# A change to a kernel

A Trainium2 kernel in raw Bass. Each change is traced through the code before it is run; then its result is given, and at the end why.

## The inputs

The reference program's inputs, by name, type and shape:

~~~text
x: float32 [4, 512, 512]
ctx_2048: float32 [4, 512, 512]
mask_BxS2_bk0: bool [4, 512]
L0_attn_q_w: float32 [512, 512]
L0_attn_q_b: float32 [512]
L0_attn_kv_w: float32 [1024, 512]
L0_attn_kv_b: float32 [1024]
L0_attn_o_w: float32 [512, 512]
L0_xattn_gamma: float32 []
L0_ffn_w_gate: float32 [2048, 512]
L0_ffn_w_up: float32 [2048, 512]
L0_ffn_w_down: float32 [512, 2048]
L1_attn_Wqkv: float32 [512, 1536]
L1_attn_bqkv: float32 [1536]
L1_attn_Wo: float32 [512, 512]
L1_attn_bo: float32 [512]
L1_ffn_gate_up_packed: int32 [2816, 64]
L1_ffn_gate_up_scales: float16 [4, 2816]
L1_ffn_down_packed: int32 [512, 176]
L1_ffn_down_scales: float16 [11, 512]
~~~

## The kernel

This version passes the check below. Parts that the changes do not touch are left out, as marked.

~~~python
from contextlib import ExitStack
import concourse.bass as bass
import numpy as np
from concourse import mybir
F32 = mybir.dt.float32
F32R = mybir.dt.float32r
BF16 = mybir.dt.bfloat16
F16 = mybir.dt.float16
I32 = mybir.dt.int32
U32 = mybir.dt.uint32
U8 = mybir.dt.uint8
U16 = mybir.dt.uint16
# ... lines 13 to 15 left out
P = 128
B, S, D = 4, 512, 512
# ... lines 18 to 21 left out
ROUND = 1.5 * 2.0 ** 23
PASSES = ((0, 0), (0, 1), (1, 0))
class Memory:
    def __init__(self, nc, tiles, names, stage):
        self.nc, self.tiles, self.names, self.stage, self.sems = nc, tiles, names, stage, []
    def sbuf(self, name, shape, dt=F32, side="left"):
        return self.tiles.enter_context(self.nc.sbuf_tensor(f"{self.stage}_{name}", shape, dt, side=side))
    def sem(self, name):
        self.sems.append(self.names.enter_context(self.nc.semaphore(f"{self.stage}_{name}")))
        return self.sems[-1]
# ... lines 32 to 38 left out
        for sem in self.sems:
            eng.sem_clear(sem)
class NormTiles:
    def __init__(self, nc, ctx, n):
# ... lines 43 to 45 left out
        self.rstd = ctx.enter_context(nc.sbuf_tensor(f"norm{n}_rstd", [P, NT], F32))
# ... lines 47 to 51 left out
def split_matmuls(pe, bank, lhs, rhs, tiles, before=None):
# ... lines 53 to 60 left out
    for sem, value in waits:
# ... lines 62 to 64 left out
def wait_tile(eng, sem, b, t, per=1, k=None):
# ... lines 66 to 75 left out
class Norm:
# ... lines 77 to 79 left out
        self.power_set, self.summed, self.measured, self.averaged, self.var_ready, self.rstd_ready, self.normed = (
            m.sem(n) for n in ("power_set", "summed", "measured", "averaged", "var_ready", "rstd_ready", "normed"))
# ... lines 82 to 91 left out
    def scale(self, dve, b, tiles=range(NT)):
# ... lines 93 to 99 left out
class TileNorm:
# ... lines 101 to 103 left out
        self.power_set, self.summed, self.measured, self.averaged, self.var_ready, self.rstd_ready, self.normed = (
            m.sem(n) for n in ("power_set", "summed", "measured", "averaged", "var_ready", "rstd_ready", "normed"))
# ... lines 106 to 126 left out
    def shift(self, pool, b, t):
        if not there(b, t):
            return
        i = t % NT
        wait_tile(pool, self.rstd_ready, b, t)
        pool.tensor_scalar(self.var[:, i:i + 1], self.mean_var[:, i, 0:1], self.rstd[:, i:i + 1], -1.0, ALU.mult,
                           ALU.mult).then_inc(self.shift_ready, 1)
    def scale_by_act(self, act, b, t):
# ... lines 135 to 138 left out
        act.activation(self.tile(b, t), self.tile(b, t), ACT.Identity, bias=self.var[:, i:i + 1],
                       scale=self.rstd[:, i:i + 1]).then_inc(self.normed, 1)
    def scale(self, dve, b, t):
# ... lines 142 to 149 left out
def rope_attention(nc, block, names, pairs, x_in, xT_in, qk_wT, v_w, o_wT, qk_bias, qk_bias_turned, v_bias, cos, sin, X, norm_tiles, banks, ident):
    NQ = 2 * NF
    with ExitStack() as ctx:
# ... lines 153 to 156 left out
        bias = m.sbuf("bias", [P, NQ])
# ... lines 158 to 169 left out
        neg = m.sbuf("neg", [P, NT])
        total = m.sbuf("total", [P, NT])
# ... lines 172 to 244 left out
        def _(pool):
            def add(b, o):
# ... lines 247 to 252 left out
                pool.tensor_tensor(qk[:, o % 2], rot[:, o % 2, 0], rot[:, o % 2, 1], ALU.add).then_inc(qk_summed, 1)
# ... lines 254 to 268 left out
        def _(act):
            act.dma_start(columns(w_raw[0], 0), columns(rows(qk_wT[0]), 0)).then_inc(q_loaded[0], 16)
            def x_highs(b, tiles=range(NF)):
                for f in tiles:
# ... lines 273 to 275 left out
                    act.activation(xT[:, 0, f], x_raw[b][:, f], ACT.Copy).then_inc(x_high, 1)
            def w_highs(o):
                w, c = divmod(o, NF)
                act.wait_ge((q_loaded, k_loaded)[w][c], 16)
                act.activation(columns(wT[:, 0, :, w], c), columns(w_raw[w], c), ACT.Copy).then_inc(w_high, 1)
            def qk_highs(b, o):
# ... lines 282 to 284 left out
                act.activation(qkT[:, 0, o], qk[:, o % 2], ACT.Copy).then_inc(qk_high, 1)
            def p_highs(b, t):
                act.wait_ge(p_turned, b * NT + t + 1)
                act.activation(pT[:, 0, t], banks[t][:], ACT.Copy).then_inc(p_high, 1)
# ... lines 289 to 293 left out
            for b in range(B):
# ... lines 295 to 298 left out
                if b == 0:
                    for e in range(NF):
                        act.wait_ge(fold_ready, e + 1)
                        act.activation(fold[:, 0, e], bank("fold", 0, e)[:], ACT.Copy).then_inc(fold_high, 1)
                    act.wait_ge(bias_ready, 1)
                    act.activation(fold_bias[:], bank("bias", 0, 0)[:], ACT.Copy).then_inc(bias_kept, 1)
                for t in range(NT):
                    act.wait_ge(v_biased, b * NT + t + 1)
                    act.activation(v[:, 0, t], v32[:, t % 2], ACT.Copy).then_inc(v_high, 1)
                if b + 1 < B:
                    x_highs(b + 1)
                for t in range(NT):
                    act.wait_ge(neg_ready, b * NT + t + 1)
                    act.activation(probs[:, t], bank("scores", b, t)[:], ACT.Exp, bias=neg[:, t:t + 1],
                                   accum_out=total[:, t:t + 1]).then_inc(probs_ready, 1)
# ... lines 314 to 321 left out
        def _(dve):
# ... lines 323 to 332 left out
            def rotate(b, o):
# ... lines 334 to 337 left out
                dve.scalar_tensor_tensor(out=r[:, 0], in0=source[:], scalar=bias[:, o:o + 1], in1=cosT[:, w],
                                         op0=ALU.add, op1=ALU.mult)
                for half in range(2):
                    to = slice(64 * half, 64 * half + 64)
                    at = slice(64 - 64 * half, 128 - 64 * half)
                    rotated = dve.scalar_tensor_tensor(out=r[to, 1], in0=source[at, :], scalar=bias_turned[to, o:o + 1],
                                                       in1=sinT[to, w], op0=ALU.add, op1=ALU.mult)
# ... lines 345 to 353 left out
            for b in range(B):
# ... lines 355 to 368 left out
                for t in range(NT):
# ... lines 370 to 372 left out
                    dve.tensor_tensor(v32[:, t % 2], bank("v", b, t)[:], fold_bias[:], ALU.add).then_inc(v_biased, 1)
                    dve.wait_ge(v_high, b * NT + t + 1)
                    dve.tensor_tensor(v[:, 1, t], v32[:, t % 2], v[:, 0, t].bitcast(F32), ALU.subtract).then_inc(v_low, 1)
                    if b:
                        norm.scale(dve, b - 1, (t,))
                for t in range(NT):
                    dve.wait_ge(scores_ready, b * NT + t + 1)
                    dve.tensor_reduce(neg[:, t:t + 1], bank("scores", b, t)[:], AX, ALU.max, negate=True).then_inc(neg_ready, 1)
# ... lines 381 to 391 left out
                dve.reciprocal(inverse[:], total[:]).then_inc(inverted, 1)
                dve.wait_ge(inverted, b + 1)
                dve.wait_ge(x_loaded[b], 16)
                for t in range(NT):
                    dve.wait_ge(out_ready, b * NT + t + 1)
                    dve.scalar_tensor_tensor(out=X[:, b, t, :], in0=bank("out", b, t)[:], scalar=inverse[:, t:t + 1],
                                             in1=X[:, b, t, :], op0=ALU.mult, op1=ALU.add).then_inc(norm.summed, 1)
        @block.tensor
        def _(pe):
# ... lines 401 to 438 left out
            to = take("bias", 0, 0)
# ... lines 440 to 467 left out
        return Past(norm, names, m.sems)
class TernaryWeights:
# ... lines 470 to 475 stand in the diff
        self.first = m.sbuf("first", [P, self.CHUNK], BF16, side="right")
        self.sums = m.sbuf("sums", [P, 3, 8], side="right")
        self.sums2 = m.sbuf("sums2", [P, 3], side="right")
        self.mean = m.sbuf("mean", [P, 3], side="right")
# ... lines 480 to 487 stand in the diff
        self.homes = [self.first[:]] + halves[:7]
    def load(self, sp, n, sources):
        w, c = divmod(n, 4)
        columns = rows(sources[w])[:, :, c * D:(c + 1) * D] if w < 2 else rows(sources[w])[:, 4 * c:4 * c + 4]
        sp.dma_start(self.chunks[n].rearrange("p (k n) -> p k n", k=4), columns).then_inc(self.loaded[n], 16)
    def sum(self, act, n, half, junk=None):
        w, c = divmod(n, 4)
        junk = self.first[:].bitcast(F32) if junk is None else junk
        act.wait_ge(self.loaded[n], 16)
        act.wait_ge(self.summed, 2 * n + half)
        act.activation(junk, self.chunks[n][:, half * 1024:half * 1024 + 1024], ACT.Abs,
                       accum_out=self.sums[:, w, 2 * c + half:2 * c + half + 1]).then_inc(self.summed, 1)
    def total(self, dve, of, n):
        dve.wait_ge(self.summed, 8 * of.stop)
        dve.tensor_reduce(self.sums2[:, of], self.sums[:, of], AX, ALU.add).then_inc(self.totals, 1)
    def means(self, dve, of, bank, n):
        dve.wait_ge(self.spread, n)
# ... lines 505 to 519 stand in the diff
    SCALE = 64 ** -0.5
    def __init__(self, nc, names, ctx_in, X):
        m = self.m = Memory(nc, None, names, "pairs")
# ... lines 523 to 533 left out
    def load(self, sp, g):
        b, pair = divmod(g, NT)
        for half in range(2):
            for h in range(2):
                to, at = slice(64 * half, 64 * half + 64), slice(64 * h, 64 * h + 64)
                sp.dma_start(self.xd[to, g % 2, h], self.X[at, b, pair, :]).then_inc(self.loaded[g % 2], 16)
                sp.dma_start(self.cd[to, g % 2, h],
                             self.ctx_in[b, pair * P + 64 * h:pair * P + 64 * h + 64]).then_inc(self.loaded[g % 2], 16)
# ... lines 542 to 559 left out
def head_attention(nc, block, names, past, pairs, start, ctxT_in, gamma_in, w_ternary, weights, X, norm_tiles, banks, ident):
    DH, NH = 64, 2
    TILES = NH * NF
    PAIRS = B * NT
# ... lines 564 to 576 stand in the diff
        xS, cH, cL = pairs.xS, pairs.cH, pairs.cL
        cT = m.sbuf("cT", [P, 2, NF, S])
        probs = m.sbuf("probs", [P, 4, D])
        pT = m.sbuf("pT", [P, 2, NH, NF, D])
        neg = m.sbuf("neg", [P, 2, TILES])
        total = m.sbuf("total", [P, 2, TILES])
        inverse = m.sbuf("inverse", [P, 2, TILES])
        spread = m.sbuf("spread", [P, 2, D])
# ... lines 585 to 590 stand in the diff
        scores_ready, neg_ready, probs_ready, p_turned, kept_by_act, kept_by_dve = (
            m.sem(n) for n in ("scores_ready", "neg_ready", "probs_ready", "p_turned", "kept_by_act", "kept_by_dve"))
        inverted, o_ready, spread_ready, spread_kept, scaled = (
            m.sem(n) for n in ("inverted", "o_ready", "spread_ready", "spread_kept", "scaled"))
        def kept(n):
            g, k = divmod(n, TILES)
            before = sum(j in BY_ACT for j in range(k))
# ... lines 598 to 605 left out
        def _(sp):
            past.over(sp)
            sp.dma_start(gamma[:], gamma_in.to_broadcast([P, 1])).then_inc(gamma_loaded, 16)
            for g in range(PAIRS):
                b, pair = divmod(g, NT)
                if g >= 2:
# ... lines 612 to 614 left out
                    pairs.load(sp, g)
# ... lines 616 to 620 left out
                    sp.dma_start(cT[:, b % 2], rows(ctxT_in[b])).then_inc(cT_loaded[b % 2], 16)
                if FIRST_LOAD <= g < FIRST_LOAD + 8:
# ... lines 623 to 630 stand in the diff
            past.over(pool)
            pool.memset(weights.ones[:], 1.0).then_inc(weights.ones_set, 1)
            pool.wait_ge(norm.power_set, 1)
            def add(g):
                b, pair = divmod(g, NT)
                pool.wait_ge(scaled, g + 1)
                pool.tensor_tensor(X[:, b, pair, :], part[:, g % 2], X[:, b, pair, :], ALU.add).then_inc(norm.summed, 1)
            for g in range(PAIRS + 1):
# ... lines 639 to 643 left out
                if g:
                    add(g - 1)
# ... lines 646 to 651 stand in the diff
            for n in range(ALL + TILES + 1):
                g, k = divmod(n, TILES)
                t = n - LAG
                if 0 <= t < ALL and t % TILES in BY_ACT:
# ... lines 656 to 659 left out
                    act.activation(to, source, ACT.Copy).then_inc(kept_by_act, 1)
                if n < ALL:
# ... lines 662 to 664 left out
                    act.activation(probs[:, n % 4], banks[n % 3][:], ACT.Exp, bias=neg[:, g % 2, k:k + 1],
                                   accum_out=total[:, g % 2, k:k + 1]).then_inc(probs_ready, 1)
                if k == 0 and g >= 2:
                    j = g - 2
                    act.wait_ge(spread_ready, j + 1)
                    if j >= 2:
                        act.wait_ge(scaled, j - 1)
# ... lines 672 to 681 stand in the diff
            norm.constants(dve)
            for n in range((PAIRS + 1) * TILES + 2):
                g, k = divmod(n, TILES)
                if (g, k) in PAST_STATISTICS_AT:
                    past.norm.statistics(dve, B - 1, PAST_STATISTICS_AT.index((g, k)))
# ... lines 687 to 690 left out
                if (g, k) in PAST_SCALE_AT:
                    past.norm.scale(dve, B - 1, (PAST_SCALE_AT.index((g, k)),))
                if n < ALL:
                    dve.wait_ge(scores_ready, n + 1)
                    dve.tensor_reduce(neg[:, g % 2, k:k + 1], banks[n % 3][:], AX, ALU.max, negate=True).then_inc(neg_ready, 1)
                t = n - LAG
                if 0 <= t < ALL and t % TILES not in BY_ACT:
# ... lines 698 to 702 left out
                if k == 2 and 1 <= g <= PAIRS:
# ... lines 704 to 707 left out
                    dve.reciprocal(inverse[:, j % 2], total[:, j % 2]).then_inc(inverted, 1)
                if k == 1 and 2 <= g <= PAIRS + 1:
# ... lines 710 to 712 left out
                    if j >= 2:
                        dve.wait_ge(norm.summed, j - 1)
                    dve.tensor_tensor(part[:, j % 2], banks[5 + j % 2][:], spread[:, j % 2], ALU.mult).then_inc(scaled, 1)
                if k == 3 and 2 <= g <= PAIRS:
                    norm.statistics(dve, 0, g - 2)
                if k == 4 and 4 <= g <= PAIRS:
                    norm.scale(dve, 0, g - 4)
                if (g, k) == (PAIRS, 5):
# ... lines 721 to 736 stand in the diff
                g, k = divmod(n, TILES)
                h, q = divmod(k, NF)
                if n < ALL:
# ... lines 740 to 747 left out
                if g == MEANS and k == 3:
                    pe.wait_ge(weights.ones_set, 1)
                    pe.wait_ge(weights.totals, 1)
                    pe.wait_ge(spread_kept, g - 1)
                    pe.matmul(banks[7][:, 0:2], weights.ones[:], weights.sums2[:, 0:2], start=True,
                              stop=True).then_inc(weights.spread, 1)
                t = n - LAG
                if 0 <= t < ALL:
                    pe.wait_ge(probs_ready, t + 1)
                    if t >= 2:
                        pe.wait_ge(*kept(t - 2))
# ... lines 759 to 762 left out
                if g >= 1 and k in (4, 6):
                    j, f0 = g - 1, k - 4
                    b, pair = divmod(j, NT)
                    if f0 == 0:
                        pe.wait_ge(cT_loaded[b % 2], 16 * (b // 2 + 1))
                        pe.wait_ge(*kept(j * TILES + 5))
                        pe.wait_ge(*kept(j * TILES + 7))
                        if j >= 2:
                            pe.wait_ge(scaled, j - 1)
                    for f in (f0, f0 + 1):
                        for hh in range(NH):
                            at = slice(DH * hh, DH * hh + DH)
                            last = pe.matmul(banks[5 + j % 2][at, :], cT[:, b % 2, f, pair * P + DH * hh:pair * P + DH * hh + DH],
                                             pT[:, j % 2, hh, f], start=f == 0, stop=f == NF - 1)
                    if f0 == 2:
# ... lines 778 to 782 left out
                        if g == MEANS:
                            pe.wait_ge(weights.measured, 1)
                        for qq in range(NF):
                            for hh in range(NH):
                                at = slice(DH * hh, DH * hh + DH)
# ... lines 788 to 792 left out
class TernaryStart:
# ... lines 794 to 796 left out
    def __init__(self, nc, names, weights, hadamard, X, banks, ident):
# ... lines 798 to 800 left out
        self.weights, self.hadamard, self.X, self.banks, self.ident = weights, hadamard, X, banks, ident
# ... lines 802 to 805 left out
        self.peak, self.step_x, self.rate = (self.place(n, [P, NT], F32, 32) for n in ("peak", "step_x", "rate"))
        self.steps = self.place("steps", [P, NT, 2], F32, 32)
        self.had_loaded, self.eye_ready = m.sem("had_loaded"), m.sem("eye_ready")
        self.peaked, self.stepped, self.rated, self.q_shifted, self.q_ready, self.q_turned, self.qT_ready = (
            m.sem(n) for n in ("peaked", "stepped", "rated", "q_shifted", "q_ready", "q_turned", "qT_ready"))
# ... lines 811 to 817 left out
    def quantized(self, dve, t):
        i = slice(t % NT, t % NT + 1)
# ... lines 820 to 826 left out
        dve.reciprocal(self.rate[:, i], self.step_x[:, i]).then_inc(self.rated, 1)
        dve.tensor_scalar(self.steps[:, t % NT], self.weights.mean[:, 0:2], self.step_x[:, i], None, ALU.mult)
        dve.wait_ge(self.rated, t + 1)
        dve.tensor_scalar(self.q32[:], x, self.rate[:, i], ROUND, ALU.mult, ALU.add).then_inc(self.q_shifted, 1)
# ... lines 831 to 833 left out
        dve.tensor_scalar(self.q[:, t % 2], self.q32[:], ROUND + self.QB - 1, ROUND, ALU.min,
# ... lines 835 to 842 left out
    def keep_q(self, act, t, bank=None):
        act.wait_ge(self.q_turned, t + 1)
        source = (self.banks[5][:] if bank is None else bank).bitcast(BF16)
        act.activation(self.qT[:, t % 2].rearrange("p f n -> p (f n)"), source[:, 0:D], ACT.Copy).then_inc(self.qT_ready, 1)
class CausalStart:
    DH, GH = 32, 4
    SCALE = DH ** -0.5
# ... lines 850 to 853 left out
    def __init__(self, nc, names, begin, top, gpsimd_copies, wqkv, qk_bias, X, banks, ident):
        m = self.m = Memory(nc, None, names, "causal_start")
        self.nc, self.begin, self.end, self.top, self.bottom = nc, begin, begin, top, top
        self.wqkv, self.qk_bias, self.X, self.banks, self.ident = wqkv, qk_bias, X, banks, ident
# ... lines 858 to 862 left out
        self.bias, self.extra = self.left("bias", [P, 2 * NF]), self.left("extra", [P, NT * GH])
        self.mask, self.lowest = self.left("mask", [P, P], I32), self.left("lowest", [P, 1])
        self.neg, self.total = self.left("neg", [P, 2, NT * GH]), self.left("total", [P, 2, NT * GH])
# ... lines 866 to 872 left out
        self.bias_loaded, self.warmed, self.masks, self.scaled_bias = (
            m.sem(n) for n in ("bias_loaded", "warmed", "masks", "scaled_bias"))
# ... lines 875 to 893 left out
    def load_bias(self, sp):
        sp.dma_start(self.bias[:], self.qk_bias).then_inc(self.bias_loaded, 16)
    def w_highs(self, act, n):
        w, c = self.PIECES[n]
        act.wait_ge(self.w_loaded[n], 16)
        act.activation(self.piece(self.wH, w, c), self.piece(self.raw, w, c), ACT.Copy,
                       scale=self.SCALE if w == 0 else 1.0).then_inc(self.w_high, 1)
# ... lines 901 to 910 left out
    def wait_split(self, pe, w, c):
        if w == 0:
            pe.wait_ge(self.q_low, c + 1)
        else:
            pe.wait_ge(self.kv_low, self.BY_GPSIMD.index((w, c)) + 1)
    def warm(self, act):
        act.wait_ge(self.bias_loaded, 16)
        act.activation(self.extra[:, 0:1], self.bias[:, 0:1], ACT.Exp).then_inc(self.warmed, 1)
    def scale_bias(self, dve):
        dve.wait_ge(self.warmed, 1)
        dve.tensor_scalar(self.bias[:, 0:NF], self.bias[:, 0:NF], self.SCALE, None, ALU.mult).then_inc(self.scaled_bias, 1)
    def turn_x(self, pe, f):
        transpose_tiles(pe, self.banks[f], self.X[:, 0][:, :, f * P:(f + 1) * P], self.ident).then_inc(self.x_turned, 1)
    def x_highs(self, act, f):
        act.wait_ge(self.x_turned, f + 1)
        act.activation(self.xT[:, 0, f], self.banks[f][:], ACT.Copy).then_inc(self.x_high, 1)
# ... lines 927 to 929 left out
    def project(self, pe, j):
        self.wait_split(pe, j, 0)
        pe.wait_ge(self.x_low, NF)
        w, at = (self.wH, self.wL), slice(j * D, j * D + P)
        split_matmuls(pe, self.banks[j][:], lambda a, k: w[a][:, k, at], lambda c, k: self.xT[:, c, k], NF).then_inc(self.qk_ready, 1)
    def column(self, G, j):
        return self.bias[:, j * NF + G % NF:j * NF + G % NF + 1]
    def high(self, act, G, j, bank):
# ... lines 938 to 943 left out
        act.activation(self.qk[:, j, 0], bank[:], ACT.Identity, bias=self.column(G, j)).then_inc(self.qk_high, 1)
    def low(self, dve, G, j, bank):
        dve.wait_ge(self.qk_high, 2 * G + j + 1)
        dve.scalar_tensor_tensor(out=self.qk[:, j, 1], in0=bank[:], scalar=self.column(G, j),
                                 in1=self.qk[:, j, 0].bitcast(F32), op0=ALU.add, op1=ALU.subtract).then_inc(self.qk_low, 1)
# ... lines 949 to 964 left out
def ternary_ffn(nc, block, names, past, start, then, w_ternary, weights, X, norm_tiles, banks, ident):
    FF = 4 * D
    NA = FF // P
    CH = FF // D
# ... lines 969 to 972 left out
    with ExitStack() as ctx:
# ... lines 974 to 991 left out
        down_home = [w_down[:, 4 * c:4 * c + 4].rearrange("p k n -> p (k n)") for c in range(CH)]
# ... lines 993 to 1000 left out
        def butterflies(eng, src, dst, h):
            s, d = halves(src, h), halves(dst, h)
            eng.tensor_tensor(d[:, :, 0], s[:, :, 0], s[:, :, 1], ALU.add)
# ... lines 1004 to 1025 left out
        def emptied(kind, t, i):
            return {"yT": (yT_ready, 2 * t + i + 1), "zT": (zT_ready, CH * t + i + 1), "y": (y_kept, CH * t + i + 1),
                    "qT": (qT_ready, t + 1)}[kind]
# ... lines 1029 to 1037 stand in the diff
                then.load_weights(sp, n)
            sp.wait_ge(z_ready, CH * TILES)
            then.load_bias(sp)
# ... lines 1041 to 1043 left out
        def _(pool):
            past.over(pool)
            for t in range(TILES):
# ... lines 1047 to 1055 left out
                norm.shift(pool, 0, t - 3)
# ... lines 1057 to 1061 left out
                then.stack(pool, 0, j, 1)
            for t in (LAST - 2, LAST - 1):
                norm.root(pool, 0, t)
# ... lines 1065 to 1076 stand in the diff
                act.activation(silu[:, c % 2], banks[c % 2][:], ACT.Silu, scale=steps[:, t % NT, 0:1]).then_inc(silu_ready, 1)
                if (t, c) in SUM_AT:
                    n, half = divmod(SUM_AT.index((t, c)), 2)
                    weights.sum(act, 8 + n, half, y[:, 0:1024])
            def keep_yT(t):
                if not tile(t):
                    return
                for g in range(2):
# ... lines 1085 to 1087 left out
                    act.activation(yT_of(t)[:, 8 * g:8 * g + 8].rearrange("p a n -> p (a n)"),
                                   bank("yT", t, g)[:].bitcast(BF16), ACT.Copy).then_inc(yT_ready, 1)
            def keep_zT(t):
                if not tile(t):
                    return
                for g in range(CH):
# ... lines 1094 to 1096 left out
                    act.activation(zT[:, 4 * g:4 * g + 4].rearrange("p a n -> p (a n)"), bank("zT", t, g)[:],
                                   ACT.Copy).then_inc(zT_ready, 1)
            def keep_y(t):
                if not tile(t):
                    return
                for c in range(CH):
# ... lines 1103 to 1105 left out
                    act.activation(y_of(t)[:, c * D:(c + 1) * D], bank("y", t, c)[:], ACT.Copy).then_inc(y_kept, 1)
            def shift_y(t):
                if not tile(t):
                    return
                act.wait_ge(y_rated, t + 1)
                act.activation(y_of(t), y_of(t), ACT.Copy, scale=rate_y[:, t % NT:t % NT + 1], bias=ROUND).then_inc(y_shifted, 1)
# ... lines 1112 to 1120 stand in the diff
                if tile(t + 1) and t >= 0:
                    n = t + 1
# ... lines 1123 to 1131 stand in the diff
                shift_y(t - 2)
            for t in range(-1, TILES):
                step(t)
# ... lines 1135 to 1151 left out
        def _(dve):
# ... lines 1153 to 1157 left out
            def round_weights(n):
                weights.shift(dve, n)
                weights.clip(dve, n)
# ... lines 1161 to 1182 left out
            def peaks(t):
                if not tile(t):
                    return
                i = slice(t % NT, t % NT + 1)
# ... lines 1187 to 1192 left out
                if t == 0:
                    dve.wait_ge(weights.measured, 2)
                dve.tensor_scalar(down_step[:, i], step_y[:, i], weights.mean[:, 2:3], NORMAL, ALU.mult, ALU.mult)
            def add_down(t):
# ... lines 1197 to 1200 left out
                dve.scalar_tensor_tensor(out=x, in0=banks[4][:], scalar=down_step[:, t % NT:t % NT + 1], in1=x,
                                         op0=ALU.mult, op1=ALU.add).then_inc(norm.summed, 1)
            def round_y(t):
# ... lines 1204 to 1207 left out
                    dve.wait_ge(y_turned, 2 * t)
                dve.tensor_scalar(yq[:], y_of(t), ROUND + QB - 1, ROUND, ALU.min, ALU.subtract).then_inc(yq_ready, 1)
# ... lines 1210 to 1239 stand in the diff
                    then.x_lows(dve, 0)
                    then.x_lows(dve, 1)
                    round_y(t - 2)
# ... lines 1243 to 1270 left out
        def _(pe):
# ... lines 1272 to 1277 left out
            def gate_up(t, c):
                if not tile(t):
                    return
                n = CH * t + c
                if c == 0:
                    pe.wait_ge(qT_ready, t + 1)
                for to, w, ready, freed in ((banks[c % 2], gate, gate_ready, silu_ready), (banks[2 + c % 2], up, up_ready, z_ready)):
                    if n >= 2:
                        pe.wait_ge(freed, n - 1)
                    if t == 0:
                        pe.wait_ge(weights.kept, (CH if w is up else 0) + c + 1)
                    for k in range(NF):
                        last = pe.matmul(to[:], qT[:, t % 2, k], w[c][:, k], start=k == 0, stop=k == NF - 1)
                    last.then_inc(ready, 1)
            def turn_y(t):
                if not tile(t):
                    return
                pe.wait_ge(yq_ready, t + 1)
                for g in range(2):
                    to = take("yT", t, g).bitcast(BF16)
                    for a in range(8):
                        last = pe.transpose(to[:, a * P:(a + 1) * P], yq[:, (8 * g + a) * P:(8 * g + a + 1) * P], eye16[:])
                    last.then_inc(y_turned, 1)
            def turn_z(t):
                if not tile(t):
                    return
                pe.wait_ge(butterfly, 3 * (t + 1))
                for g in range(CH):
                    to = take("zT", t, g)
                    for k in range(4):
                        last = pe.transpose(to[:, k * P:(k + 1) * P], z2[:, t % 2, (4 * g + k) * P:(4 * g + k + 1) * P], ident)
                    last.then_inc(z_turned, 1)
# ... lines 1310 to 1318 left out
            def down(t):
                if not tile(t):
# ... lines 1321 to 1344 stand in the diff
                    start.turn_q(pe, t + 1, take("qT", t + 1, 0))
                if t == LAST:
# ... lines 1347 to 1355 left out
            turn_y(LAST - 2)
            turn_z(LAST - 1)
            down(LAST - 2)
            products(LAST - 1)
            turn_z(LAST)
            then.project(pe, 0)
            products(LAST)
            turn_y(LAST - 1)
            then.project(pe, 1)
            down(LAST - 1)
            turn_y(LAST)
            down(LAST)
        return Past(norm, names, m.sems)
def causal_attention(nc, block, names, past, first, start, v_bias, wo, bo_row, later, own_head, X, norm_tiles, banks, ident):
# ... lines 1370 to 1389 left out
    with ExitStack() as ctx:
# ... lines 1391 to 1393 left out
        mask, lowest, neg, total, weight = first.mask, first.lowest, first.neg, first.total, first.weight
# ... lines 1395 to 1403 left out
        spread = m.sbuf("spread", [P, S])
# ... lines 1405 to 1407 left out
        bo = spread[:]
# ... lines 1409 to 1424 left out
        later_tiles = slice(0, LATER)
# ... lines 1426 to 1433 left out
        def exps_done(n):
            G, k = divmod(n, STEPS)
            return G * NT * GH + sum(HEADS[:k + 1])
        def unit_kept(n):
            G, u = divmod(n, NU)
            first = sum(one in BY_ACT for one in range(u))
# ... lines 1440 to 1442 left out
        def tile(n):
# ... lines 1444 to 1447 left out
            return view, i, h, heads, slice(i * GH + h, i * GH + h + heads)
# ... lines 1449 to 1454 left out
        def _(sp):
# ... lines 1456 to 1468 left out
            start.load(sp)
        @block.gpsimd
        def _(pool):
# ... lines 1472 to 1482 left out
            for G in range(1, GROUPS + 1):
# ... lines 1484 to 1486 left out
                if G % NF in (2, 0):
# ... lines 1488 to 1493 left out
                    for t in (0, 1) if G % NF else (2, 3):
                        pool.tensor_tensor(X[:, past_b, t, :], X[:, past_b, t, :], o_bias[:], ALU.add).then_inc(biased, 1)
# ... lines 1496 to 1499 left out
        def _(act):
            past.over(act)
            def x_highs(b, f, bank):
                act.wait_ge(x_turned, b * NF + f + 1)
                act.activation(xT[:, 0, f], banks[bank][:], ACT.Copy).then_inc(x_high, 1)
            def keep(G, u):
                act.wait_ge(p_turned, G * NU + u + 1)
                act.wait_ge(values_done, G)
                i, j = UNITS[u]
                act.activation(pT[:, ROW[j] + i - j].rearrange("p h t -> p (h t)"), banks[3 + (G * NU + u) % 2][:],
                               ACT.Copy).then_inc(kept_by_act, 1)
            def keep_v(b, t):
                act.wait_ge(v_ready, b * NT + t + 1)
                act.wait_ge(values_done, b * NF)
                act.activation(v[:, t], banks[6 + t % 2][:], ACT.Copy).then_inc(v_kept, 1)
            def exps(n):
# ... lines 1516 to 1522 left out
                for one in range(heads):
                    at = columns.start + one
                    act.activation(probs_of(i)[:, h + one], view[:, one], ACT.Exp, bias=neg[:, G % 2, at:at + 1],
                                   accum_out=total[:, G % 2, at:at + 1]).then_inc(probs_ready, 1)
            def own_weights(G):
                act.wait_ge(*((counted, G) if G else (counts, NT + 1)))
                act.activation(own_columns, by_tile(neg[:, G % 2, later_tiles]), ACT.Exp,
                               bias=lowest[:, 0:1]).then_inc(weights_ready, 1)
            def keep_spread(G):
# ... lines 1532 to 1534 left out
                act.activation(spread[:], banks[7][:], ACT.Copy).then_inc(spread_kept, 1)
            for n in range(GROUPS * STEPS + 10):
                G, k = divmod(n, STEPS)
                b, g = divmod(G, NF)
                for u in BY_ACT:
                    if (k - TURN[u] - 1) % STEPS == 0 and 0 <= (n - TURN[u] - 1) // STEPS < GROUPS:
                        keep((n - TURN[u] - 1) // STEPS, u)
# ... lines 1542 to 1558 left out
        def _(dve):
# ... lines 1560 to 1564 left out
            def keep(G, u):
                dve.wait_ge(p_turned, G * NU + u + 1)
                dve.wait_ge(values_done, G)
                i, j = UNITS[u]
                dve.tensor_copy(pT[:, ROW[j] + i - j].rearrange("p h t -> p (h t)"),
                                banks[3 + (G * NU + u) % 2][:]).then_inc(kept_by_dve, 1)
            def tops(n):
# ... lines 1572 to 1581 left out
                if i == NT - 1:
                    dve.tensor_reduce(neg[:, G % 2, columns], view, AX, ALU.max, negate=True).then_inc(neg_ready, 1)
                else:
                    dve.tensor_reduce(neg[:, G % 2, columns], view, AX, ALU.max, negate=True).then_inc(tops_ready, 1)
# ... lines 1586 to 1588 left out
            def invert(G):
# ... lines 1590 to 1597 left out
                dve.tensor_tensor(old[:, later_tiles], old[:, later_tiles], extra[:, later_tiles],
                                  ALU.add).then_inc(wholed, 1)
# ... lines 1600 to 1846 left out
class Fp4Weights:
# ... lines 1848 to 1857 left out
        self.shift = m.sbuf("shift", [P, 1], I32)
# ... lines 1859 to 1864 left out
    def load(self, sp, i, gu_packed):
        words = gu_packed.rearrange("(g j) i c -> j g i c", g=self.NG)
        if i >= self.ROOM:
            sp.wait_ge(self.packed, i - self.ROOM + 1)
        for nibble in range(4):
            sp.dma_start(self.raw[32 * nibble:32 * nibble + 32, :, i % self.ROOM],
                         words[:, :, i]).then_inc(self.loaded[i % self.ROOM], 16)
# ... lines 1872 to 1898 left out
class MemoryStart:
    def __init__(self, nc, names, ctx_in, ctxT_in, mask_in, X, banks, ident):
        m = self.m = Memory(nc, None, names, "start")
        self.ctx_in, self.ctxT_in, self.mask_in, self.X, self.banks, self.ident = ctx_in, ctxT_in, mask_in, X, banks, ident
# ... lines 1903 to 1925 left out
    def load(self, sp):
        for k in range(NF):
            self.key_piece(sp, 0, k)
        self.load_mask(sp, 0)
        for k in range(NT):
            self.value_piece(sp, 0, k)
# ... lines 1932 to 1943 left out
def memory_attention(nc, block, names, past, start, weights, then, fp4_in, X, norm_tiles, banks, ident):
    SCALE = D ** -0.5
# ... lines 1946 to 1952 left out
    with ExitStack() as stack:
# ... lines 1954 to 1964 left out
        neg = m.sbuf("neg", [P, NT])
        total = m.sbuf("total", [P, NT])
# ... lines 1967 to 2104 left out
        def _(dve):
# ... lines 2106 to 2136 left out
            def add(s):
# ... lines 2138 to 2230 left out
class Fp4Start:
# ... lines 2232 to 2235 left out
        self.weights, self.d_packed, self.d_scales, self.banks, self.ident = weights, d_packed, d_scales, banks, ident
# ... lines 2237 to 2248 left out
    def load(self, sp):
        sp.dma_start(self.d_raw[:], self.d_packed).then_inc(self.d_loaded, 16)
        sp.dma_start(self.d_scale[:], self.d_scales.to_broadcast([4, 32, 5, D])).then_inc(self.ds_loaded, 16)
# ... lines 2252 to 2262 left out
def fp4_ffn(nc, block, names, past, start, weights, out, X, norm_tiles, banks, ident):
# ... lines 2264 to 2269 left out
    with ExitStack() as stack:
# ... lines 2271 to 2297 left out
        def scale(n, g, half):
# ... lines 2299 to 2403 left out
        def _(dve):
# ... lines 2405 to 2453 left out
            def add(k):
# ... lines 2455 to 2511 left out
        def _(pe):
# ... lines 2513 to 2528 left out
            def gate_up(n, half):
                b, i = divmod(n, NI)
                for g in range(NG):
                    if half:
                        pe.wait_ge(*((gate_odd, 2 * n + g // 2 + 1) if g % 2 else (gate_even, 2 * n + g // 2 + 1)))
                    elif i:
                        up_emptied(n - 1, g)
                    else:
                        pe.wait_ge(x_high, NG * b + g + 1)
                        pe.wait_ge(x_low, NG * b + g + 1)
                        if n == 0 and g == 2:
                            past.over(pe)
                    sums(n, g, half, (gate_ready, up_ready)[half])
# ... lines 2542 to 2581 left out
def decoder_kernel(nc, ins, out):
    with ExitStack() as ctx:
# ... lines 2584 to 2586 left out
        banks = [ctx.enter_context(nc.psum_tensor(f"bank{n}", [P, 512], F32)) for n in range(8)]
# ... lines 2588 to 2590 left out
        with nc.Block() as block:
# ... lines 2592 to 2608 left out
            with ExitStack() as shared:
# ... lines 2610 to 2612 left out
                w_ternary = (i["w_gate"], i["w_up"], i["w_down"])
# ... lines 2614 to 2703 left out
~~~

## The check

Each version is built for the chip and then run in the instruction-level simulator with its race detector on. The run must end, and the outputs must be finite and agree with the reference within bounds. A version can fail by a data race, a semaphore race, a deadlock, NaN or inf, wrong values, a read of memory that it has not written, or a refusal by the build. The simulator fills memory that was never written with NaN and refuses most reads of bytes that still belong to an earlier tile.

## Change 1, to the kernel above

~~~diff
--- before.py
+++ after.py
@@ -470,6 +470,8 @@
     FF = 4 * D
     CHUNK = FF
     EPS = 1e-5
+    SHIFT_BY_ACT = (0, 1, 2, 10, 11)
+    CLIP_BY_POOL = (3, 4, 5, 6, 7)
     def __init__(self, nc, ctx, names):
         m = self.m = Memory(nc, ctx, names, "weights")
         self.raw = [m.sbuf(f"raw{w}", [P, 4, self.CHUNK], side="right") for w in range(2)]
@@ -480,8 +482,10 @@
         self.rate = m.sbuf("rate", [P, 3], side="right")
         self.ones = m.sbuf("ones", [P, P], side="right")
         self.loaded = [m.sem(f"loaded_{n}") for n in range(12)]
-        self.ones_set, self.summed, self.totals, self.spread, self.measured, self.rated, self.shifted, self.clipped, self.kept = (
-            m.sem(n) for n in ("ones_set", "summed", "totals", "spread", "measured", "rated", "shifted", "clipped", "kept"))
+        self.ones_set, self.summed, self.totals, self.spread, self.measured, self.rated, self.kept = (
+            m.sem(n) for n in ("ones_set", "summed", "totals", "spread", "measured", "rated", "kept"))
+        self.shifted_by_act, self.shifted_by_dve, self.clipped_by_pool, self.clipped_by_dve = (
+            m.sem(n) for n in ("shifted_by_act", "shifted_by_dve", "clipped_by_pool", "clipped_by_dve"))
         raw = [self.raw[n // 4][:, n % 4] for n in range(8)]
         self.chunks = raw + [raw[n] for n in (2, 3, 6, 7)]
         halves = [raw[n].bitcast(BF16)[:, h * self.CHUNK:(h + 1) * self.CHUNK] for n in (0, 1, 4, 5) for h in range(2)]
@@ -505,15 +509,30 @@
         dve.tensor_scalar(self.mean[:, of], bank, 1.0 / float(self.FF * D), self.EPS, ALU.mult, ALU.max).then_inc(self.measured, 1)
         dve.wait_ge(self.measured, n)
         dve.reciprocal(self.rate[:, of], self.mean[:, of]).then_inc(self.rated, 1)
+    def shifted(self, n):
+        if n in self.SHIFT_BY_ACT:
+            return self.shifted_by_act, self.SHIFT_BY_ACT.index(n) + 1
+        return self.shifted_by_dve, n + 1 - sum(k < n for k in self.SHIFT_BY_ACT)
+    def clipped(self, n):
+        if n in self.CLIP_BY_POOL:
+            return self.clipped_by_pool, self.CLIP_BY_POOL.index(n) + 1
+        return self.clipped_by_dve, n + 1 - sum(k < n for k in self.CLIP_BY_POOL)
     def shift(self, dve, n):
         dve.wait_ge(self.rated, n // 8 + 1)
         dve.tensor_scalar(self.chunks[n], self.chunks[n], self.rate[:, n // 4:n // 4 + 1], ROUND, ALU.mult,
-                          ALU.add).then_inc(self.shifted, 1)
+                          ALU.add).then_inc(self.shifted_by_dve, 1)
+    def shift_by_act(self, act, n):
+        act.wait_ge(self.rated, n // 8 + 1)
+        act.activation(self.chunks[n], self.chunks[n], ACT.Copy, scale=self.rate[:, n // 4:n // 4 + 1],
+                       bias=ROUND).then_inc(self.shifted_by_act, 1)
     def clip(self, dve, n):
-        dve.wait_ge(self.shifted, n + 1)
-        dve.tensor_scalar(self.chunks[n], self.chunks[n], ROUND + 1, ROUND - 1, ALU.min, ALU.max).then_inc(self.clipped, 1)
+        dve.wait_ge(*self.shifted(n))
+        dve.tensor_scalar(self.chunks[n], self.chunks[n], ROUND + 1, ROUND - 1, ALU.min, ALU.max).then_inc(self.clipped_by_dve, 1)
+    def clip_by_pool(self, pool, n):
+        pool.wait_ge(*self.shifted(n))
+        pool.tensor_scalar(self.chunks[n], self.chunks[n], ROUND + 1, ROUND - 1, ALU.min, ALU.max).then_inc(self.clipped_by_pool, 1)
     def keep(self, act, n, home=None):
-        act.wait_ge(self.clipped, n + 1)
+        act.wait_ge(*self.clipped(n))
         act.wait_ge(self.kept, n)
         act.activation(self.homes[n] if home is None else home, self.chunks[n], ACT.Copy, bias=-ROUND).then_inc(self.kept, 1)
 class HeadPairs:
@@ -564,13 +583,15 @@
     ALL = PAIRS * TILES
     LAG = 3
     BY_ACT = (1, 3, 4, 6, 7)
-    FIRST_LOAD, FIRST_SUM, MEANS = 1, 3, 13
+    FIRST_LOAD, FIRST_SUM, MEANS = 1, 3, 11
     PAST_STATISTICS_AT = ((0, 3), (0, 5), (0, 7), (1, 0))
     PAST_SCALE_AT = ((3, 0), (3, 2), (3, 5), (3, 7))
     CLEAR_AT = PAIRS - NT + 1
-    SHIFT_AT = ((14, 2), (14, 7), (15, 6), (16, 2))
-    CLIP_AT = ((14, 6), (15, 2), (15, 7), (16, 6))
-    KEEP_AT = ((15, 5), (16, 1), (16, 3), (16, 6))
+    SHIFT_BY_ACT_AT = {(11, 7): 0, (12, 3): 1, (12, 7): 2}
+    CLIP_AT = {(12, 6): 0, (13, 2): 1, (13, 6): 2}
+    SHIFT_AT = {(14, 2): 3, (14, 6): 4, (15, 2): 5, (15, 6): 6, (16, 2): 7}
+    CLIP_BY_POOL_AT = {14: (3, 4), 15: (5, 6), 16: (7,)}
+    KEEP_AT = {(13, 3): 0, (13, 7): 1, (14, 5): 2, (15, 1): 3, (15, 5): 4, (16, 1): 5, (16, 3): 6, (16, 6): 7}
     with ExitStack() as ctx:
         m = Memory(nc, ctx, names, "heads")
         pairs.room(m)
@@ -585,6 +606,7 @@
         part = m.sbuf("part", [P, 2, D])
         gamma = m.sbuf("gamma", [P, 1])
         gamma_eye = m.sbuf("gamma_eye", [P, P])
+        warmed = m.sbuf("warmed", [P, 1])
         norm = TileNorm(m, X, norm_tiles)
         gamma_loaded, gamma_ready = m.sem("gamma_loaded"), m.sem("gamma_ready")
         cT_loaded = [m.sem(f"cT_loaded_{slot}") for slot in range(2)]
@@ -623,8 +645,8 @@
                     weights.load(sp, g - FIRST_LOAD, w_ternary)
             sp.wait_ge(pairs.stacked, PAIRS)
             start.load_hadamard(sp)
-            for n in (8, 9):
-                sp.wait_ge(weights.kept, n - 5)
+            for n, kept_first in ((8, 3), (9, 4), (10, 7), (11, 8)):
+                sp.wait_ge(weights.kept, kept_first)
                 weights.load(sp, n, w_ternary)
         @block.gpsimd
         def _(pool):
@@ -646,6 +668,8 @@
                 if g + 2 < PAIRS:
                     pairs.lows(pool, g + 2)
                 norm.root(pool, 0, g - 2)
+                for n in CLIP_BY_POOL_AT.get(g, ()):
+                    weights.clip_by_pool(pool, n)
         @block.scalar
         def _(act):
             past.over(act)
@@ -672,10 +696,13 @@
                     act.activation(spread[:, j % 2], banks[7][:], ACT.Copy).then_inc(spread_kept, 1)
                 if k in (3, 5) and FIRST_SUM <= g < FIRST_SUM + 8:
                     weights.sum(act, g - FIRST_SUM, (3, 5).index(k))
+                if (g, k) in SHIFT_BY_ACT_AT:
+                    weights.shift_by_act(act, SHIFT_BY_ACT_AT[g, k])
                 if (g, k) in KEEP_AT:
-                    weights.keep(act, KEEP_AT.index((g, k)))
+                    weights.keep(act, KEEP_AT[g, k])
+                if n == ALL:
+                    act.activation(warmed[:], neg[:, 0, 0:1], ACT.Silu)
             start.keep_q(act, 0)
-            weights.keep(act, 4)
         @block.vector
         def _(dve):
             past.over(dve)
@@ -721,16 +748,14 @@
                     norm.scale(dve, 0, PAIRS - 3)
                 if (g, k) == (PAIRS, 7):
                     start.quantized(dve, 0)
-                    weights.shift(dve, 4)
-                    weights.clip(dve, 4)
                 if g == MEANS - 1 and k == 6:
                     weights.total(dve, slice(0, 2), 1)
                 if g == MEANS and k == 5:
                     weights.means(dve, slice(0, 2), banks[7][:, 0:2], 1)
                 if (g, k) in SHIFT_AT:
-                    weights.shift(dve, SHIFT_AT.index((g, k)))
+                    weights.shift(dve, SHIFT_AT[g, k])
                 if (g, k) in CLIP_AT:
-                    weights.clip(dve, CLIP_AT.index((g, k)))
+                    weights.clip(dve, CLIP_AT[g, k])
         @block.tensor
         def _(pe):
             for n in range(ALL + TILES):
@@ -1029,9 +1054,6 @@
         @block.sync
         def _(sp):
             past.over(sp)
-            for n in (10, 11):
-                sp.wait_ge(weights.kept, n - 3)
-                weights.load(sp, n, w_ternary)
             sp.wait_ge(weights.kept, 12)
             sp.wait_ge(up_ready, CH * TILES)
             for n in range(4):
@@ -1065,12 +1087,10 @@
         @block.scalar
         def _(act):
             past.over(act)
-            SUM_AT = ((0, 2), (0, 3), (1, 0), (1, 1), (1, 2), (1, 3), (2, 0), (2, 1))
+            SUM_AT = ((0, 0), (0, 1), (0, 2), (0, 3), (1, 0), (1, 1), (1, 2), (1, 3))
             def silus(t, c):
                 if not tile(t):
                     return
-                if t == 0 and c:
-                    weights.keep(act, 4 + c)
                 act.wait_ge(gate_ready, CH * t + c + 1)
                 if CH * t + c >= 2:
                     act.wait_ge(z_ready, CH * t + c - 1)
@@ -1112,9 +1132,15 @@
             def step(t):
                 silus(t, 0)
                 silus(t, 1)
+                if t == 3:
+                    weights.shift_by_act(act, 11)
                 keep_yT(t - 3)
                 keep_zT(t - 2)
                 silus(t, 2)
+                if t == 2:
+                    weights.shift_by_act(act, 10)
+                if t == 3:
+                    weights.keep(act, 9, down_home[1])
                 norm.scale_by_act(act, 0, t - 4)
                 keep_y(t - 2)
                 silus(t, 3)
@@ -1123,9 +1149,8 @@
                     if n >= 2:
                         act.wait_ge(up_ready, CH * (n - 1))
                     start.keep_q(act, n, bank("qT", n, 0)[:])
-                if t in (2, 3):
-                    for n in (2 * t + 4, 2 * t + 5):
-                        weights.keep(act, n, down_home[n - 8])
+                for n in {2: (8,), 3: (10, 11)}.get(t, ()):
+                    weights.keep(act, n, down_home[n - 8])
                 if t == LAST:
                     for f in range(NF):
                         then.x_highs(act, f)
@@ -1210,30 +1235,31 @@
             def step(t):
                 z_chunk(t, 0)
                 if t == 0:
-                    round_weights(7)
                     quantized(1)
+                if t == 2:
+                    weights.total(dve, slice(2, 3), 2)
+                if t == 3:
+                    weights.clip(dve, 10)
                 butterfly_stage(t - 1, 0)
                 z_chunk(t, 1)
+                if t == 2:
+                    weights.means(dve, slice(2, 3), banks[4][:, 0:1], 2)
+                    round_weights(8)
                 butterfly_stage(t - 1, 1)
-                if t == 2:
-                    weights.total(dve, slice(2, 3), 2)
                 z_chunk(t, 2)
                 if t > 0:
                     quantized(t + 1)
+                if t == 2:
+                    round_weights(9)
+                if t == 3:
+                    weights.clip(dve, 11)
                 butterfly_stage(t - 1, 2)
                 if t == -1:
-                    for n in (5, 6):
-                        round_weights(n)
                     past.norm.statistics(dve, 0, TILES - 1)
                 if t in (0, 1):
                     past.norm.scale(dve, 0, TILES - 2 + t)
                 if t == 2:
                     dve.wait_ge(past.norm.normed, TILES)
-                if t == 2:
-                    weights.means(dve, slice(2, 3), banks[4][:, 0:1], 2)
-                if t in (2, 3):
-                    for n in (2 * t + 4, 2 * t + 5):
-                        round_weights(n)
                 z_chunk(t, 3)
                 peaks(t - 2)
                 if t == LAST:
@@ -1321,24 +1347,25 @@
                     return
                 if t == 0:
                     pe.wait_ge(weights.measured, 2)
-                    pe.wait_ge(weights.kept, 12)
                 else:
                     pe.wait_ge(norm.summed, t)
                 for g in range(2):
                     pe.wait_ge(yT_ready, 2 * t + g + 1)
                     for a in range(8 * g, 8 * g + 8):
+                        if t == 0 and a % 4 == 0:
+                            pe.wait_ge(weights.kept, 9 + a // 4)
                         last = pe.matmul(banks[4][:], yT_of(t)[:, a], w_down[:, a], start=a == 0, stop=a == NA - 1)
                 last.then_inc(down_ready, 1)
             def step(t):
                 gate_up(t, 0)
                 gate_up(t, 1)
-                turn_y(t - 3)
-                turn_z(t - 2)
-                gate_up(t, 2)
                 if t == 2:
                     pe.wait_ge(weights.totals, 2)
                     pe.matmul(banks[4][:, 0:1], weights.ones[:], weights.sums2[:, 2:3], start=True,
                               stop=True).then_inc(weights.spread, 1)
+                turn_y(t - 3)
+                turn_z(t - 2)
+                gate_up(t, 2)
                 products(t - 2)
                 gate_up(t, 3)
                 if tile(t + 1) and t >= 0:
~~~

### Trace

1. Hunks in order.
- Weights class: adds SHIFT_BY_ACT and CLIP_BY_POOL; replaces `shifted` and `clipped` by four semaphores, one per engine and job.
- `shifted(n)` and `clipped(n)` return semaphore and value; adds `shift_by_act` and `clip_by_pool`; `keep` waits on `clipped(n)`.
- Head attention: MEANS 13 to 11; new tables SHIFT_BY_ACT_AT, CLIP_AT, SHIFT_AT, CLIP_BY_POOL_AT, KEEP_AT.
- New SBUF tile `warmed` [P, 1].
- SP loads chunks 8 to 11 here after kept 3, 4, 7, 8.
- Pool clips at the end of iterations 14, 15 and 16.
- Act shifts 0, 1, 2, keeps 0 to 7 inside the loop, and adds a Silu into `warmed`; `keep(act, 4)` after the loop goes.
- DVE drops shift and clip 4 and indexes the dicts.
- FFN: SP loads of 10, 11 removed; SUM_AT earlier; shifts 10, 11 on Act; keep 9 moved; DVE rounding and means moved; PE waits for kept per down chunk, and the means matmul into bank 4 moves up.

2. Semaphore arithmetic. Shifted by Act: 0, 1, 2, 10, 11 give 1 to 5. By DVE: n = 3 gives 4 - 3 = 1, n = 7 gives 5, n = 8 gives 6, n = 9 gives 7. Clipped by Pool: 3 to 7 give 1 to 5. By DVE: 0, 1, 2 give 1, 2, 3; n = 8 gives 9 - 5 = 4; n = 11 gives 7. Issue order on DVE is 0, 1, 2, 8, 9, 10, 11 and on Act 0, 1, 2, 10, 11, so each count is met by the intended increment.

3. Chunk homes. `self.homes = [self.first[:]] + halves[:7]`: home 1 is raw 0 low half, home 3 raw 1, home 5 raw 4, home 7 raw 5. `act.wait_ge(self.kept, n)` means chunk 0 is read before home 1 is written, chunk 1 before home 3, chunk 4 before home 5, chunk 5 before home 7. Chunks 8 to 11 live in raw 2, 3, 6, 7; the loads wait kept 3, 4, 7, 8, that is after those chunks are read. No overlap.

4. Means at g = 11. Sums run on Act at g = 3 to 10, k = 3 and 5, the last at (10, 5). DVE `total` at (10, 6) waits summed 16. PE at (11, 3) waits totals 1 and `spread_kept` 10, which Act gives at (11, 0) for j = 9. DVE `means` at (11, 5); PE's next use of bank 7 at (11, 6) waits measured 1. Act's shift 0 at (11, 7) waits rated 1. Every wait looks back in the schedule.

5. DVE clips and early keeps. Clip 0 at (12, 6) waits the Act shift of (11, 7); clip 1 at (13, 2) that of (12, 3); clip 2 at (13, 6) that of (12, 7). Keep 0 at (13, 3), keep 1 at (13, 7), keep 2 at (14, 5) come after their clips. Free of cycles.

6. Operands of the new instructions. Pool's `tensor_scalar` works on `chunks[n]` in SBUF, and the Trainium skill's PSUM page bars GpSimd only from PSUM. Act's Copy takes a [P, 1] scale and an immediate bias, both of which the ScalarE page allows. The Silu reads `neg[:, 0, 0:1]`, written long before by DVE. Legal.

7. Does Pool reach its clips in time for Act's keeps? In the Pool loop iteration g first runs `if g: add(g - 1)`, and `add` holds `pool.wait_ge(scaled, g + 1)` with its own argument, so iteration g waits scaled g. Then come lows, root, and the clips. DVE raises scaled at `if k == 1 and 2 <= g <= PAIRS + 1`, j = g - 2: scaled count j + 1 arrives at DVE (j + 2, 1).

8. First trip, Pool iteration 14: add(13) needs scaled 14, j = 13, at DVE (15, 1). That product reads `spread[:, 13 % 2]`, copied by Act at (15, 0). Act's keep 3 stands at (15, 1), after that copy. Pool adds, runs root(12) (statistics at DVE (14, 3)), clips 3 (DVE shift at (14, 2)) and 4. Act stalls at (15, 1) but is released.

9. Middle trip, iteration 15: add(14) needs scaled 15, at DVE (16, 1), reading the spread that Act copies at (16, 0). Keep 5 is at Act (16, 1), after the copy. Clip 5 needs the shift of (15, 2), clip 6 that of (15, 6). Keep 6 at (16, 3) also follows. Released again, with no slack of a whole pair.

10. Last trip, iteration 16: add(15) needs scaled 16, j = 15, so g = 17: DVE (17, 1), inside `range((PAIRS + 1) * TILES + 2)`, whose last n is 137. That instruction multiplies by `spread[:, 15 % 2]`. Act writes it in `if k == 0 and g >= 2: j = g - 2`, with j = 15 at g = 17, k = 0, n = 136, the last trip of `range(ALL + TILES + 1)`. Keep 7 is in KEEP_AT at (16, 6), n = 134. Its wait is `clipped_by_pool` >= 5, raised only by clip 7, which stands in Pool iteration 16 behind add(15).

11. Is there a way out of that ring? Act at n = 134 waits for Pool clip 7; Pool waits for scaled 16; DVE must wait for Act's copy at n = 136, which Act's queue places behind keep 7. DVE's wait lines (710 to 712) are left out, but the product reads what Act writes at n = 136, so the ordering must come from something Act does at or after that trip. Pool issues in program order and cannot bring clip 7 forward: `add` is called above the clip loop. DVE's shift 7 at (16, 2) is done but does not help. The former keep at (16, 6) waited only for a DVE clip; that is what changed. The ring is closed on every schedule.

12. Remaining places, briefly. In the FFN, keeps 8 to 11 on Act follow their DVE clips; PE's `9 + a // 4` gives 9 to 12, matching kept counts. The means matmul into bank 4 comes before the first `down` of tile 0, which waits measured 2. Which banks `take` uses is in left-out lines. None of this is reached, since head attention stops first.

13. Forecast: Act at (16, 6), Pool at add(15) and DVE at (17, 1) should wait on each other for ever. No earlier race or illegal operand was found, so the expected first failure is a deadlock, certain on any timing.

Verdict before the run: it deadlocks (chance of passing: 3 in 100).

### Result

The version deadlocked.

~~~text
DeadlockException: Deadlock detected!
simulate(): machine quiescent with 9 timeline(s) still parked — deadlock:
  Core 0: DVE waits for ACT, ACT waits for PL, PL waits for DVE.
  Core 0: DVE is stuck at I-4210 (EventSemaphore, just before kernel.py:742): heads_spread_kept (Sem215) is 15 and must be >= 16. ACT I-3516 (Activation, kernel.py:696) would add 1, but comes 3 instructions after I-3512, where ACT is stuck.
  Core 0: ACT is stuck at I-3512 (EventSemaphore, just before kernel.py:537): weights_clipped_by_pool (Sem183) is 4 and must be >= 5. PL I-2778 (TensorScalarPtr, kernel.py:533) would add 1, but comes 3 instructions after I-2772, where PL is stuck.
  Core 0: PL is stuck at I-2772 (TensorTensor, kernel.py:659): heads_scaled (Sem216) is 15 and must be >= 16. DVE I-4211 (TensorTensor, kernel.py:742) would add 1, but comes 1 instruction after I-4210, where DVE is stuck.
  Core 0: SP is stuck at I-2501 (DMACopy, kernel.py:496): weights_kept (Sem180) is 7 and must be >= 8. ACT I-3513 (Activation, kernel.py:537) would add 1, but comes 1 instruction after I-3512, where ACT is stuck; 4 more instructions would add to it.
  Core 0: PE is stuck at I-7737 (EventSemaphore, just before kernel.py:1316): heads_summed (Sem195) is 15 and must be >= 16. PL I-2772 (TensorTensor, kernel.py:659) would add 1, but PL is 
~~~

## Trying a fix

Steps 10 and 11 found this ring: ACT's keep 7 at (16, 6) wants `weights_clipped_by_pool` 5 (has 4), PL's add(15) wants `heads_scaled` 16 (has 15), and DVE wants `heads_spread_kept` 16 (has 15). With keep 7 left at (16, 6) and clip 7 on Pool, clip 7 must precede add(15). Iteration 15's end suits: it follows add(14), and shift 7 at (16, 2) precedes the ring.

~~~diff
--- before.py
+++ after.py
@@ -591,5 +591,5 @@
     CLIP_AT = {(12, 6): 0, (13, 2): 1, (13, 6): 2}
     SHIFT_AT = {(14, 2): 3, (14, 6): 4, (15, 2): 5, (15, 6): 6, (16, 2): 7}
-    CLIP_BY_POOL_AT = {14: (3, 4), 15: (5, 6), 16: (7,)}
+    CLIP_BY_POOL_AT = {14: (3, 4), 15: (5, 6, 7)}
     KEEP_AT = {(13, 3): 0, (13, 7): 1, (14, 5): 2, (15, 1): 3, (15, 5): 4, (16, 1): 5, (16, 3): 6, (16, 6): 7}
     with ExitStack() as ctx:
~~~

Clip 7 now needs only Pool's add(14), fed at DVE (16, 1), and DVE's shift at (16, 2); both precede Act's keep at (16, 6). Order and counts of the clips stay the same, and no memory is added. Pool holds back add(15) and root(14) until shift 7; no printed DVE work up to (16, 2) needs them. The main risk is a later fault in the feed-forward stage, where bank 4 is used earlier and some users are unprinted. Chance of passing: 80 in 100.

The patched version failed with a semaphore race.

~~~text
SemaphoreRace: Pool (I-5826) clears semaphore 195:heads_summed from 16 to 0 and is not ordered after SP (I-5778)'s wait for it >= 16, which this update can make false again: on hardware the wait may pass before that, after it, or never.
~~~

### A second try, on top of the first

The run shows that the ring of the first try is gone; a second fault, which it hid, now shows. Pool clears `heads_summed`, and nothing orders that clear after SP's wait for 16. The wait is likely the one inside the feed-forward block's `past.over(sp)`, and the clear likely stands in Pool's left-out lines there. Before the change SP followed that call with the loads of chunks 10 and 11; Act's sums waited for `loaded[10]` and `loaded[11]`, so SP's wait came before Act's later work, and so likely before the clear. The change moved both loads ahead of the call. SP's next printed acts wait for `weights.kept` 12, much later. One load must follow `past.over(sp)` again. Chunk 11 suffices: its first sum is now at (1, 2), where chunk 10's used to be.

~~~diff
--- before.py
+++ after.py
@@ -646,5 +646,5 @@
             sp.wait_ge(pairs.stacked, PAIRS)
             start.load_hadamard(sp)
-            for n, kept_first in ((8, 3), (9, 4), (10, 7), (11, 8)):
+            for n, kept_first in ((8, 3), (9, 4), (10, 7)):
                 sp.wait_ge(weights.kept, kept_first)
                 weights.load(sp, n, w_ternary)
@@ -1055,4 +1055,6 @@
         def _(sp):
             past.over(sp)
+            sp.wait_ge(weights.kept, 8)
+            weights.load(sp, 11, w_ternary)
             sp.wait_ge(weights.kept, 12)
             sp.wait_ge(up_ready, CH * TILES)
~~~

SP's wait now precedes load 11, whose completion Act awaits at (1, 2), the place where the old kernel first learned of it through chunk 10. Kept 8 still guards raw 7, from which chunk 7 is read, and every load count stays. No ring arises: kept 8 and summed 16 come from head attention. The risks are that the clear, which is not printed, was ordered by another path, and that the early use of bank 4 still hides a fault. Chance of passing: 80 in 100.

The patched version passed the check.

The run confirms both moves together: with clip 7 ahead of add(15) and load 11 after `past.over(sp)`, no ring and no race is left; the patched version was not run on a chip. It cures both faults. It gives up the load of chunk 11 inside head attention. Where Pool clears, and by which path ACT's wait for a load reaches that clear, was a guess at left-out lines. "One load must follow" is too strong: any edge from SP's wait to the clear would do.

## Why change 1 failed

Each of these queues stays at a wait until it is met, and nothing behind it starts; this comes from the code and the message. Before the change the keep at (16, 6) was that of chunk 3, and its clip stood on DVE at (16, 6), ahead of DVE's wait at (17, 1); keep 7 stood in the feed-forward stage, behind all of ACT's work in head attention.

The second rule is the race detector's. A clear takes the count back to 0, so it has to be ordered after every wait for that count. SP's wait had an edge out before the change, through loads whose completion ACT awaited.

A chip would hang too in the first case: the waits are the kernel's own semaphores, and the debugging page lists unsatisfiable waits as a cause of hangs.

The trace in hindsight. The forecast of a deadlock was right, and steps 10 and 11 decided it. It did not foresee the semaphore race behind it: step 1 lists the SP loads as removed from the FFN, and step 3 checks only their data.

Step 7's "first" is not supported: lines 639 to 643, left out, stand ahead of `if g:` in the Pool loop; the ring does not depend on it. Recounted: (16, 6) is n = 134, (17, 0) is 136, the last trip of `range(ALL + TILES + 1)`; DVE's range ends at 137; DVE's clip counts 4 and 7 for chunks 8 and 11 hold.

Step 11 inferred DVE's wait from left-out lines; the message names it. Steps 8 and 9 are borne out by counts of 15 and by four Pool clips done. Step 12 rested partly on the unseen `take`; in the first run PE was stuck just before kernel.py:1316, the `gate_up` matmul, so the lines that step 12 discusses did not run, though the patched version runs that code with chunk 11 loaded there and passes.

To carry over. When work moves to another engine's queue, list the waits that stand ahead of it there, and check that none of them, followed through the other queues, needs an instruction placed after the consumer of the moved work; do this for the last trip as well. When work leaves a place, ask also which earlier wait on that queue it made known to the others, and whether a semaphore clear relied on that.
